# A change to a kernel

A Trainium2 kernel in Tile for eight cores. Each change is traced through the code before it is run; then its result is given, and at the end why.

## The inputs

From the reference program:

~~~python
kernel_name = 'mk_decoder_preln_d1_seqx_r4_3567b8'
~~~

The reference program's inputs, by name, type and shape, before any split over the cores:

~~~text
x: bfloat16 [64, 256, 256]
ctx_1024: bfloat16 [64, 120, 256]
L0_attn_W: bfloat16 [768, 256]
L0_attn_b: bfloat16 [768]
L0_xattn_Wq: bfloat16 [256, 256]
L0_xattn_Wkv: bfloat16 [32, 256]
L0_xattn_Wc: bfloat16 [256, 256]
L0_ffn_W_router: bfloat16 [256, 4]
L0_ffn_W1: bfloat16 [4, 256, 1024]
L0_ffn_b1: bfloat16 [4, 1024]
L0_ffn_Wo: bfloat16 [1024, 256]
L0_ffn_bo: bfloat16 [256]
L0_ffn_ln_gamma: bfloat16 [256]
L0_ffn_ln_beta: bfloat16 [256]
~~~

## The kernel

This version passes the check below. Parts that the changes do not touch are left out, as marked.

~~~python
from concourse import bass, mybir
from concourse.masks import make_identity
from concourse.kernels.custom_comms.mesh import tile_mesh_allgather_device
BF = mybir.dt.bfloat16
F32 = mybir.dt.float32
ALU = mybir.AluOpType
ACTF = mybir.ActivationFunctionType
AX = mybir.AxisListType
GROUPS = [list(range(8))]
NB = 8
M = 120
SCALE = 0.25
NEG = -1.0e30
SORTED = (4, 2, 2)
FIRST = [sum(SORTED[:g]) for g in range(3)]
GROUP = [g for g, n in enumerate(SORTED) for _ in range(n)]
TILES = [n * 2 + 3 for n in SORTED]
CAP = [n * 256 for n in SORTED]
I32 = mybir.dt.int32
U32 = mybir.dt.uint32
LIMIT_SELF = 3600.0 / 540
LIMIT_CROSS = 3600.0 * 16 / 270
def input_shard_spec():
    return {}
class Consts:
    pass
def load_consts(tc, nc, ins, cp, wp):
    c = Consts()
    c.ident = cp.tile([128, 128], BF, name="ident")
    make_identity(nc, c.ident[:])
    raw = [wp.tile([128, 2, 1024], BF, tag=f"raw{i}", name=f"raw{i}") for i in range(2)]
# ... lines 32 to 34 left out
    brow = wp.tile([1, 512], BF, name="brow")
# ... lines 36 to 44 left out
    c.wr = cp.tile([128, 2, 4], BF, name="wr")
    c.rows = raw[1][0:1, 1280:1792].rearrange("p (a c) -> p a c", c=256)
    c.bo = cp.tile([1, 256], BF, name="bo")
    c.wo = cp.tile([128, 8, 256], BF, name="wo")
    c.ones = cp.tile([128, 256], BF, name="ones")
    nc.vector.memset(c.ones[:], 1.0)
    c.kz = [cp.tile([128, 2, 8, 256], BF, name=f"kz{i}") for i in range(3)]
    nc.vector.memset(c.kz[0][:], 0.0)
    c.prio = cp.tile([128, 2, 4], F32, name="prio")
    for e in range(4):
        nc.gpsimd.memset(c.prio[:, :, e:e + 1], float(4 - e))
    c.mhalf = cp.tile([128, 2], F32, name="mhalf")
    nc.gpsimd.memset(c.mhalf[:], -0.5)
    c.eps = cp.tile([128, 2], F32, name="eps")
    nc.gpsimd.memset(c.eps[:, 0:1], 1e-5)
    nc.gpsimd.memset(c.eps[:, 1:2], 0.0)
    c.wkeo = cp.tile([128, 2, 2, 4, 32], BF, name="wkeo")
    nc.gpsimd.memset(c.wkeo[:], 0.0)
    return c
def load_late(nc, ins, c):
    nc.sync.dma_start(out=c.wr[:], in_=ins["L0_ffn_W_router"][:, :].rearrange("(k p) e -> p k e", p=128))
    nc.sync.dma_start(out=c.rows[:, 0, :], in_=ins["L0_ffn_ln_gamma"][:].unsqueeze(0))
    nc.sync.dma_start(out=c.rows[:, 1, :], in_=ins["L0_ffn_ln_beta"][:].unsqueeze(0))
    nc.sync.dma_start(out=c.bo[0:1, :], in_=ins["L0_ffn_bo"][:].unsqueeze(0))
    nc.sync.dma_start(out=c.wo[:], in_=ins["L0_ffn_Wo"][:, :].rearrange("(i p) o -> p i o", p=128))
def transposed_weight(nc, ps, c, dst, src, lo, hi, act=False):
    for i in range(lo, hi):
        pt = ps.tile([128, 2, 128], BF, tag="mm", name="wt_ps")
        for k in range(2):
            nc.tensor.transpose(pt[:, k, :], src[:, i, k * 128:(k + 1) * 128], c.ident[:])
        if act and i % 2:
            nc.scalar.copy(out=dst[:, :, i * 128:(i + 1) * 128], in_=pt[:])
        else:
            nc.vector.tensor_copy(out=dst[:, :, i * 128:(i + 1) * 128], in_=pt[:])
def prep_biases(nc, cp, ps, c):
    c.wT = cp.tile([128, 2, 768], BF, name="wT")
    c.bqv = cp.tile([128, 2], F32, name="bqv")
    pt = ps.tile([128, 2, 1], F32, tag="mm", name="bq_ps")
    for i in range(2):
        nc.tensor.matmul(pt[:, i, :], lhsT=c.brow[:, i * 128:(i + 1) * 128], rhs=c.ones[0:1, 0:1], start=True, stop=True)
    nc.vector.tensor_copy(out=c.bqv[:], in_=pt[:, :, 0])
    c.bvb = cp.tile([128, 2, 256], F32, name="bvb")
    pb = ps.tile([128, 2, 256], F32, tag="mm", name="bv_ps")
    for j in range(2):
        nc.tensor.matmul(pb[:, j, :], lhsT=c.ones[0:1, 0:128], rhs=c.brow[:, 256:512], start=True, stop=True)
    nc.vector.tensor_copy(out=c.bvb[:], in_=pb[:])
def prep_xattn_weights(nc, cp, ps, c):
    c.wqT = cp.tile([128, 2, 256], BF, name="wqT")
    transposed_weight(nc, ps, c, c.wqT, c.wq_raw, 0, 2)
    c.wcT = cp.tile([128, 2, 256], BF, name="wcT")
    transposed_weight(nc, ps, c, c.wcT, c.wc_raw, 0, 2)
    c.wkvT = cp.tile([128, 2, 32], BF, name="wkvT")
    pt = ps.tile([128, 2, 32], BF, tag="mm", name="wkvt_ps")
# ... lines 98 to 104 left out
def prep_late(nc, cp, ps, c):
    c.gb = cp.tile([128, 2, 256], F32, name="gb")
    gps = ps.tile([128, 2, 256], F32, tag="mm", name="gb_ps")
    nc.tensor.matmul(gps[:], lhsT=c.ones[0:1, 0:128], rhs=c.rows, start=True, stop=True)
    nc.vector.tensor_copy(out=c.gb[:], in_=gps[:])
    c.bob = cp.tile([128, 256], F32, name="bob")
    bps = ps.tile([128, 256], F32, tag="mm", name="bo_ps")
    nc.tensor.matmul(bps[:], lhsT=c.ones[0:1, 0:128], rhs=c.bo[:], start=True, stop=True)
    nc.vector.tensor_copy(out=c.bob[:], in_=bps[:])
def ln_stats(nc, wk, x, tag):
    st = wk.tile([128, 2, 6], F32, tag=tag + "st", name="ln_st")
    mv = wk.tile([128, 2, 2], F32, tag=tag + "mv", name="ln_mv")
    for j in range(2):
        nc.vector.bn_stats(out=st[:, j, :], in_=x[:, j, :])
        nc.vector.bn_aggr(out=mv[:, j, :], in_=st[:, j, :])
    return mv
def rstd_act(nc, wk, c, mv, tag, ret=False):
    r = wk.tile([128, 2], F32, tag=tag + "rs", name="rs")
    nc.scalar.activation(out=r[:], in_=mv[:, :, 1], func=ACTF.Ln, bias=c.eps[:, 0:1])
    last = nc.scalar.activation(out=r[:], in_=r[:], func=ACTF.Exp, scale=-0.5)
    return (r, last) if ret else r
def rstd_pool(nc, wk, c, mv, eps, tag):
    r = wk.tile([128, 2], F32, tag=tag + "rs", name="rs")
    nc.vector.tensor_scalar(out=r[:], in0=mv[:, :, 1], scalar1=eps, scalar2=None, op0=ALU.add)
    nc.gpsimd.tensor_tensor(out=r[:], in0=r[:], in1=c.mhalf[:], op=ALU.pow)
    return r
def ln_apply(eng, x, mv, r, out):
    for j in range(2):
        eng.tensor_scalar(out=out[:, j, :], in0=x[:, j, :], scalar1=mv[:, j, 0:1], scalar2=r[:, j:j + 1],
                          op0=ALU.subtract, op1=ALU.mult)
def transpose_tokens(nc, wk, ps, c, src, tag, bufs=None):
    pt = ps.tile([128, 2, 256], BF, tag="mm", name="tt_ps")
    for j in range(2):
        for k in range(2):
            nc.tensor.transpose(pt[:, k, j * 128:(j + 1) * 128], src[:, j, k * 128:(k + 1) * 128], c.ident[:])
    dst = wk.tile([128, 2, 256], BF, tag=tag, name=tag, bufs=bufs)
    nc.vector.tensor_copy(out=dst[:], in_=pt[:])
    return dst
def normalize_half(nc, wk, pv, out):
    r = wk.tile([128, 2, 8, 1], F32, tag="nh_r", name="nh_r")
    nc.vector.reciprocal(out=r[:], in_=pv[:, :, :, 16:17])
    nc.vector.tensor_tensor(out=out.rearrange("p j (h d) -> p j h d", h=8), in0=pv[:, :, :, 0:16],
                            in1=r[:].to_broadcast([128, 2, 8, 16]), op=ALU.mult)
class Phase1:
    def __init__(self, nc, wk, pst, ps, c, xin, cin, x1, x2, st):
        self.nc, self.wk, self.pst, self.ps, self.c = nc, wk, pst, ps, c
        self.xin, self.cin, self.x1, self.x2, self.st = xin, cin, x1, x2, st
        self.d = [{} for _ in range(NB)]
        self.steps = []
    def at(self, slot, prio, fn, *a):
        self.steps.append((slot, prio, len(self.steps), fn, a))
    def plan(self):
        for b in range(NB):
            t = 12 * b
            if b > 0:
                offs = (1, 2, 3, 4, 5, 6, 8) if b == 1 else (t - 20, t - 19, t - 15, t - 14, t - 12, t - 10, t - 9)
                fns = (self.p_stats, self.p_rstd, self.p_apply, self.p_trans, self.p_q, self.p_k, self.p_v)
                for o, fn in zip(offs, fns):
                    self.at(o, 5, fn, b)
            for m in range(2):
                for i in range(4):
                    s0 = t + 6 * m + i
                    self.at(s0 - 1, 0, self.a_s, b, m, i)
                    self.at(s0, 1, self.a_exp, b, m, i)
                    self.at(s0 + (2.5 if i == 3 else 2), 2, self.a_pv, b, m, i)
                self.at(t + 6 * m + 6, 3, self.a_norm, b, m)
            u = t + 12
            self.at(t + 7, 6, self.ctx_kvt, b)
            self.at(t + 10, 6, self.ctx_mk, b)
            o = (1, 2, 2.5, 3, 4, 5, 6.5) if b == NB - 1 else (1, 2, 3, 4.5, 5.5, 6.5, 9)
            self.at(u + o[0], 4, self.b_stats, b)
            self.at(u + o[1], 4, self.b_rstd, b)
# ... lines 177 to 180 left out
            self.at(u + o[6], 3, self.b_count, b)
            s1, sm, w = (8, 2, u + 13) if b == NB - 1 else (10, 6, u + 20)
            for m in range(2):
                for i in range(2):
# ... lines 185 to 187 left out
                    self.at(s0 + 1, 2, self.l_pv, b, m, i)
                self.at(u + s1 + sm * m + (2 if sm == 2 else 3), 3, self.l_norm, b, m)
            if b == NB - 1:
                o = (0, 1, 1.3, 1.6, 1.9, 2.5, 3.6, 4.6)
            else:
                o = (0, 1, 2, 3, 4) + ((5.5, 7.5, 9) if b == NB - 2 else (8, 10, 12))
            fns = (self.o_trans, self.o_proj, self.r_stats, self.r_rstd, self.r_apply, self.r_trans, self.r_logits,
                   self.r_place)
            for k, fn in enumerate(fns):
                self.at(w + o[k], 4 if k < 6 else 9, fn, b)
    def run(self):
        for _, _, _, fn, a in sorted(self.steps, key=lambda e: e[:3]):
            fn(*a)
    def p_stats(self, b):
        self.d[b]["mv"] = ln_stats(self.nc, self.wk, self.xin[b], "a")
    def p_rstd(self, b):
        self.d[b]["r"] = rstd_act(self.nc, self.wk, self.c, self.d[b]["mv"], "a")
    def p_apply(self, b):
        d = self.d[b]
        d["xn"] = self.wk.tile([128, 2, 256], BF, tag="xna", name="xna", bufs=2)
        ln_apply(self.nc.vector, self.xin[b], d["mv"], d["r"], d["xn"])
    def p_trans(self, b):
        d = self.d[b]
        d["xnT"] = transpose_tokens(self.nc, self.wk, self.ps, self.c, d["xn"], "xnTa", 2)
    def p_q(self, b):
        self.p_qk(b, 0)
    def p_k(self, b):
        self.p_qk(b, 1)
    def p_qk(self, b, which):
        nc, c, d = self.nc, self.c, self.d[b]
        xnT = d["xnT"]
        pq = self.ps.tile([128, 2, 256], F32, tag="mm", name="pq")
# ... lines 220 to 224 left out
        if which == 0:
            d["q"] = self.wk.tile([128, 2, 256], BF, tag="qT", name="qT")
            nc.vector.tensor_tensor(out=d["q"][:], in0=pq[:], in1=c.bqv[:].unsqueeze(2).to_broadcast([128, 2, 256]),
                                    op=ALU.add)
        else:
            kz = d["kz"] = c.kz[b % 3]
            kT = self.wk.tile([128, 2, 256], BF, tag="kT", name="kT", bufs=2)
            nc.vector.tensor_copy(out=kT[:], in_=pq[:])
            for h in range(8):
                eng = nc.scalar if b == 0 and h % 2 else nc.sync
                eng.dma_start(out=kz[16 * h:16 * h + 16, :, h, :], in_=kT[16 * h:16 * h + 16, :, :])
    def p_v(self, b):
        nc, c, d = self.nc, self.c, self.d[b]
        xnT = d["xnT"]
        v = d["v"] = self.wk.tile([128, 2, 16, 17], BF, tag="v", name="v")
        nc.gpsimd.memset(v[:, :, :, 16:17], 1.0)
        pvv = self.ps.tile([128, 2, 256], F32, tag="mm", name="pvv")
        for s in range(2):
            for k in range(2):
                nc.tensor.matmul(pvv[:, s, :], lhsT=xnT[:, k, s * 128:(s + 1) * 128], rhs=c.wT[:, k, 512:768],
                                 start=(k == 0), stop=(k == 1))
        nc.vector.tensor_tensor(out=v[:, :, :, 0:16], in0=pvv[:].rearrange("p s (h d) -> p s h d", h=16),
                                in1=c.bvb[:].rearrange("p s (h d) -> p s h d", h=16), op=ALU.add)
    def a_s(self, b, m, i):
        nc, d = self.nc, self.d[b]
        kz, q = d["kz"], d["q"]
        sp = d["sp", m, i] = self.ps.tile([128, 2, 512], F32, tag="S", name="sp")
        for e in range(2):
            h = i * 2 + e
            nc.tensor.matmul(sp[:, e, 128:384], lhsT=kz[:, m, h, 0:128], rhs=q[:, m, 0:256], start=True, stop=True)
            nc.tensor.matmul(sp[:, e, 0:128], lhsT=kz[:, m, h, 128:256], rhs=q[:, m, 128:256], start=True, stop=True)
    def a_exp(self, b, m, i):
        nc, d = self.nc, self.d[b]
        sp = d.pop(("sp", m, i))
        pT = d["pT", m, i] = self.wk.tile([128, 2, 3, 128], BF, tag="pT", name="pT", bufs=5)
        nc.scalar.activation(out=pT[:].rearrange("p h b t -> p h (b t)"), in_=sp[:, :, 0:384], func=ACTF.Exp,
                             scale=SCALE)
        nc.gpsimd.affine_select(out=pT[:, :, 0:2, :], in_=pT[:, :, 0:2, :], pattern=[[0, 2], [0, 2], [1, 128]],
                                compare_op=ALU.is_ge, fill=0.0, base=0, channel_multiplier=-1)
    def a_pv(self, b, m, i):
        nc, d = self.nc, self.d[b]
        if i == 0:
            d["pva"] = self.ps.tile([128, 2, 8, 17], F32, tag="pv", name="pva")
        pv, v = d["pva"], d["v"]
        pT = d.pop(("pT", m, i))
        for gi in range(2):
            hl = i * 2 + gi
            h = m * 8 + hl
            nc.tensor.matmul(pv[:, 0, hl, :], lhsT=pT[:, gi, 1, :], rhs=v[:, 0, h, :], start=True, stop=True)
            nc.tensor.matmul(pv[:, 1, hl, :], lhsT=pT[:, gi, 2, :], rhs=v[:, 0, h, :], start=True, stop=False)
            nc.tensor.matmul(pv[:, 1, hl, :], lhsT=pT[:, gi, 0, :], rhs=v[:, 1, h, :], start=False, stop=True)
    def a_norm(self, b, m):
        nc, d = self.nc, self.d[b]
        at = self.wk.tile([128, 2, 128], F32, tag="at", name="at", bufs=2)
        normalize_half(nc, self.wk, d["pva"], at[:])
        if m == 0:
            self.x1[b] = self.wk.tile([128, 2, 256], F32, tag="x1", name="x1", bufs=4)
        cs = slice(m * 128, m * 128 + 128)
        nc.gpsimd.tensor_tensor(out=self.x1[b][:, :, cs], in0=at[:], in1=self.xin[b][:, :, cs], op=ALU.add)
    def ctx_kvt(self, b):
        nc, c, d, ctx = self.nc, self.c, self.d[b], self.cin[:, b, :]
        pt = self.ps.tile([128, 2, M], BF, tag="mm", name="ct_ps")
        for k in range(2):
            nc.tensor.transpose(pt[:, k, :], ctx[:, k * 128:(k + 1) * 128], c.ident[0:M, 0:M])
        d["kvT"] = self.wk.tile([128, 2, M], BF, tag="kvT", name="kvT")
        nc.vector.tensor_copy(out=d["kvT"][:], in_=pt[:])
    def ctx_mk(self, b):
        nc, c, d = self.nc, self.c, self.d[b]
        kvT = d["kvT"]
        mk = d["mk"] = self.wk.tile([128, 2, M], BF, tag="mk", name="mk")
        pm = self.ps.tile([128, 2 * M + 16], F32, tag="mm", name="mk_ps")
# ... lines 296 to 304 left out
        d["vx"] = self.wk.tile([M, 17], F32, tag="vx", name="vx")
        nc.gpsimd.memset(d["vx"][:, 16:17], 1.0)
        nc.vector.tensor_copy(out=d["vx"][:, 0:16], in_=pm[0:M, 2 * M:2 * M + 16])
    def b_stats(self, b):
        self.d[b]["mv"] = ln_stats(self.nc, self.wk, self.x1[b], "b")
    def b_rstd(self, b):
        self.d[b]["r"] = rstd_act(self.nc, self.wk, self.c, self.d[b]["mv"], "b")
    def b_apply(self, b):
        d = self.d[b]
        d["xn"] = self.wk.tile([128, 2, 256], BF, tag="xnb", name="xnb", bufs=2)
        ln_apply(self.nc.vector, self.x1[b], d["mv"], d["r"], d["xn"])
    def b_trans(self, b):
        d = self.d[b]
        d["xnT"] = transpose_tokens(self.nc, self.wk, self.ps, self.c, d["xn"], "xnTb")
    def b_q(self, b):
        nc, c, d = self.nc, self.c, self.d[b]
        xnT = d["xnT"]
        pq = self.ps.tile([128, 2, 256], F32, tag="mm", name="pq2")
        for m in range(2):
            for k in range(2):
                nc.tensor.matmul(pq[:, m, :], lhsT=c.wqT[:, k, m * 128:(m + 1) * 128], rhs=xnT[:, k, :],
                                 start=(k == 0), stop=(k == 1))
        d["qT"] = self.wk.tile([128, 2, 256], BF, tag="qT2", name="qT2")
        nc.scalar.copy(out=d["qT"][:], in_=pq[:])
    def b_pick(self, b):
        nc, wk, d = self.nc, self.wk, self.d[b]
        qT, kvT = d["qT"], d["kvT"]
        sc = self.ps.tile([128, 2, M], F32, tag="mm", name="sc")
# ... lines 333 to 336 left out
        mx = wk.tile([128, 2, 1], F32, tag="xmx", name="xmx")
        nc.vector.reduce_max(out=mx[:], in_=sc[:], axis=AX.X)
        oh = d["oh"] = wk.tile([128, 2, M], BF, tag="xoh", name="xoh")
        nc.vector.tensor_tensor(out=oh[:], in0=sc[:], in1=mx[:].to_broadcast([128, 2, M]), op=ALU.is_equal)
        nm = wk.tile([128, 2, 1], F32, tag="xnm", name="xnm")
        nc.vector.reduce_sum(out=nm[:], in_=oh[:], axis=AX.X)
        nrb = d["nrb"] = wk.tile([128, 2, 1], BF, tag="xnrb", name="xnrb")
        with nc.allow_low_precision(reason="1/ties is a reciprocal of a small integer"):
            nc.vector.reciprocal(out=nrb[:], in_=nm[:])
    def b_count(self, b):
        nc, d = self.nc, self.d[b]
        cn = self.ps.tile([M, 1], F32, tag="mm", name="cn")
        for j in range(2):
            nc.tensor.matmul(cn[:], lhsT=d["oh"][:, j, :], rhs=d["nrb"][:, j, :], start=(j == 0), stop=(j == 1))
        d["vc"] = self.wk.tile([M, 17], BF, tag="vc", name="vc")
        nc.vector.tensor_scalar(out=d["vc"][:], in0=d["vx"][:], scalar1=cn[:], scalar2=None, op0=ALU.mult)
    def l_s(self, b, m, i):
        nc, d = self.nc, self.d[b]
        sp = d["lp", m, i] = self.ps.tile([M, 2, 2, 256], F32, tag="S", name="lp")
        for eo in range(2):
            for gi in range(2):
                rows = slice(32 * (i * 2 + gi), 32 * (i * 2 + gi) + 32)
                nc.tensor.matmul(sp[:, gi, eo, :], lhsT=d["mk"][rows, eo, :], rhs=d["qT"][rows, m, :], start=True,
                                 stop=True)
    def l_exp(self, b, m, i):
        nc, d = self.nc, self.d[b]
        sp = d.pop(("lp", m, i))
        pT = d["pX", m, i] = self.wk.tile([M, 4, 256], BF, tag="pX", name="pX")
        self.last = nc.scalar.activation(out=pT[:].rearrange("p h t -> p (h t)"), in_=sp[:].rearrange("p a b t -> p (a b t)"),
                             func=ACTF.Exp, scale=SCALE)
    def l_pv(self, b, m, i):
        nc, d = self.nc, self.d[b]
        if i == 0:
            d["pvb"] = self.ps.tile([128, 2, 8, 17], F32, tag="pv", name="pvb")
        pT = d.pop(("pX", m, i))
        for hh in range(4):
            for j in range(2):
                nc.tensor.matmul(d["pvb"][:, j, i * 4 + hh, :], lhsT=pT[:, hh, j * 128:(j + 1) * 128], rhs=d["vc"][:],
                                 start=True, stop=True)
    def l_norm(self, b, m):
        d = self.d[b]
        if m == 0:
            d["ao"] = self.wk.tile([128, 2, 256], BF, tag="ao", name="ao", bufs=2)
        normalize_half(self.nc, self.wk, d["pvb"], d["ao"][:, :, m * 128:m * 128 + 128])
    def o_trans(self, b):
        d = self.d[b]
        d["aoT"] = transpose_tokens(self.nc, self.wk, self.ps, self.c, d["ao"], "aoT", 2)
    def o_proj(self, b):
        nc, c, d = self.nc, self.c, self.d[b]
        py = self.ps.tile([128, 2, 256], F32, tag="mm", name="py")
        for j in range(2):
            for k in range(2):
                nc.tensor.matmul(py[:, j, :], lhsT=d["aoT"][:, k, j * 128:(j + 1) * 128], rhs=c.wcT[:, k, :],
                                 start=(k == 0), stop=(k == 1))
        self.x2[b] = self.wk.tile([128, 2, 256], F32, tag="x2", name="x2", bufs=NB)
        nc.vector.tensor_tensor(out=self.x2[b][:], in0=py[:], in1=self.x1[b][:], op=ALU.add)
    def r_stats(self, b):
        self.d[b]["mv"] = ln_stats(self.nc, self.wk, self.x2[b], "c")
    def r_rstd(self, b):
        self.d[b]["r"] = rstd_pool(self.nc, self.wk, self.c, self.d[b]["mv"], 1e-5, "c")
    def r_apply(self, b):
        d = self.d[b]
        d["xn3"] = self.wk.tile([128, 2, 256], BF, tag="xn3", name="xn3", bufs=3)
        ln_apply(self.nc.vector, self.x2[b], d["mv"], d["r"], d["xn3"])
    def r_trans(self, b):
        d = self.d[b]
        d["xnT3"] = transpose_tokens(self.nc, self.wk, self.ps, self.c, d["xn3"], "xnTc", 2)
    def r_logits(self, b):
        nc, wk, ps, c, d = self.nc, self.wk, self.ps, self.c, self.d[b]
        xn, xnT = d["xn3"], d["xnT3"]
        lg = ps.tile([128, 2, 4], F32, tag="mm", name="lg")
# ... lines 408 to 411 left out
        mx = wk.tile([128, 2, 1], F32, tag="rmx", name="rmx")
        nc.vector.reduce_max(out=mx[:], in_=lg[:], axis=AX.X)
        eq = wk.tile([128, 2, 4], F32, tag="req", name="req")
# ... lines 415 to 420 left out
    def r_place(self, b):
        self.moe.place(b, self.d[b]["xn3"])
class Moe:
    def __init__(self, tc, nc, ins, cp, wp, dp, wk, ps, c, x2, last, share):
        self.tc, self.nc, self.ins, self.wp, self.wk, self.ps, self.c = tc, nc, ins, wp, wk, ps, c
        self.x2, self.last, self.share = x2, last, share
        G = range(len(SORTED))
        self.xs = [dp.tile([4 * CAP[g], 256], BF, name=f"xs{g}") for g in G]
        self.ys = [dp.tile([TILES[g] * 128, 256], F32, name=f"ys{g}") for g in G]
        self.oh = [cp.tile([128, 2 * SORTED[g], 4], BF, name=f"moh{g}") for g in G]
        self.run = [cp.tile([128, 2 * SORTED[g] + 1, 4], BF, name=f"mrun{g}") for g in G]
        self.pos = [cp.tile([128, 2 * SORTED[g]], F32, name=f"mpos{g}") for g in G]
        self.idx = [cp.tile([128, 2 * SORTED[g]], I32, name=f"midx{g}") for g in G]
        self.gix = [cp.tile([128, 2 * SORTED[g]], I32, name=f"mgix{g}") for g in G]
        self.tab = [cp.tile([1, TILES[g]], I32, name=f"mtab{g}") for g in G]
        self.tri = cp.tile([128, 128], BF, name="mtri")
        self.one = cp.tile([128, 128], BF, name="mone")
        self.ebase = [cp.tile([128, 4], F32, name=f"mebase{g}") for g in G]
        self.tio = cp.tile([128, max(TILES)], F32, name="mtio")
        self.brow = cp.tile([4, 1024], BF, name="mbrow")
        self.bcol = cp.tile([128, 4, 8], F32, name="mbcol")
        self.bias = [cp.tile([128, TILES[g], 8], F32, name=f"mbias{g}") for g in G]
        self.zero = cp.tile([128, 256], BF, name="mzero")
        self.sent = [[] for _ in G]
        self.t = [[{} for _ in range(TILES[g])] for g in G]
    def setup(self):
# ... lines 447 to 459 left out
    def bias_columns(self):
        nc = self.nc
        pt = self.ps.tile([128, 8, 4], BF, tag="mm", name="b1_ps")
        for i in range(8):
            nc.tensor.transpose(pt[:, i, :], self.brow[:, i * 128:i * 128 + 128], self.c.ident[0:4, 0:4])
        col = self.wk.tile([128, 4, 8], F32, tag="bcol", name="bcol", bufs=1)
        nc.vector.tensor_copy(out=col[:].rearrange("p e i -> p i e"), in_=pt[:])
        nc.vector.tensor_copy(out=self.bcol[:, 0, :], in_=col[:, 0, :])
        nc.vector.tensor_tensor(out=self.bcol[:, 1:4, :], in0=col[:, 1:4, :], in1=col[:, 0:3, :], op=ALU.subtract)
    def blank(self, g):
        rows = self.xs[g][:, :].rearrange("(n p) c -> p n c", p=128)
        n = 4 * CAP[g] // 128
        self.nc.sync.dma_start(out=rows, in_=self.zero[:].unsqueeze(1).to_broadcast([128, n, 256]))
    def onehot(self, b):
        j = 2 * (b - FIRST[GROUP[b]])
        return self.oh[GROUP[b]][:, j:j + 2, :]
    def count(self, b):
        g = GROUP[b]
        for j in range(2 * (b - FIRST[g]), 2 * (b - FIRST[g]) + 2):
            self.nc.gpsimd.tensor_tensor(out=self.run[g][:, j + 1, :], in0=self.run[g][:, j, :],
                                         in1=self.oh[g][:, j, :], op=ALU.add)
    def place(self, b, xn):
        nc, g = self.nc, GROUP[b]
        j0 = 2 * (b - FIRST[g])
        pr = self.ps.tile([128, 2, 4], F32, tag="mm", name="pr")
# ... lines 485 to 487 left out
        r = self.wk.tile([128, 2, 4], F32, tag="mr", name="mr")
# ... lines 489 to 492 left out
        for j in range(2):
            s = nc.gpsimd.indirect_dma_start(
                out=self.xs[g][:, :], out_offset=bass.IndirectOffsetOnAxis(
                    ap=self.idx[g][:, j0 + j:j0 + j + 1].bitcast(U32), axis=0),
                in_=xn[:, j, :], in_offset=None)
            for e in self.sent[g]:
                self.tc.declare_no_dep(s.ins, e, reason="every token has a row of its own")
            self.sent[g].append(s.ins)
    def route(self, g):
        nc, wk, n2, nt = self.nc, self.wk, 2 * SORTED[g], TILES[g]
        pc = self.ps.tile([128, 4], F32, tag="mm", name="pc")
        nc.tensor.matmul(pc[:], lhsT=self.one[:], rhs=self.run[g][:, n2, :], start=True, stop=True)
        n = wk.tile([128, 4], I32, tag=f"rn{g}", name="rn", bufs=1)
        nc.vector.tensor_scalar(out=n[:], in0=pc[:], scalar1=127.0, scalar2=None, op0=ALU.add)
        nc.vector.tensor_single_scalar(n[:], n[:], 7, op=ALU.arith_shift_right)
        t = wk.tile([128, 4], F32, tag=f"rt{g}", name="rt", bufs=1)
        nc.vector.tensor_copy(out=t[:], in_=n[:])
        cu = wk.tile([128, 5], F32, tag=f"rc{g}", name="rc", bufs=1)
# ... lines 511 to 513 left out
        w = wk.tile([128, 4], F32, tag=f"rw{g}", name="rw", bufs=1)
        nc.vector.tensor_scalar(out=w[:], in0=t[:], scalar1=-128.0, scalar2=float(CAP[g]), op0=ALU.mult, op1=ALU.add)
        row = wk.tile([128, nt], F32, tag=f"rr{g}", name="rr", bufs=1)
        bias = self.bias[g]
        nc.vector.tensor_copy(out=bias[:], in_=self.bcol[:, 0:1, :].to_broadcast([128, nt, 8]))
        nc.vector.tensor_scalar(out=row[:], in0=self.tio[:, 0:nt], scalar1=128.0, scalar2=None, op0=ALU.mult)
        m = wk.tile([128, nt], F32, tag=f"rm{g}", name="rm", bufs=2)
        v = wk.tile([128, nt, 8], F32, tag=f"rv{g}", name="rv", bufs=2)
        for e in range(3):
            nc.vector.tensor_scalar(out=m[:], in0=self.tio[:, 0:nt], scalar1=cu[:, e + 1:e + 2], scalar2=None, op0=ALU.is_ge)
            nc.vector.scalar_tensor_tensor(out=row[:], in0=m[:], scalar=w[:, e:e + 1], in1=row[:], op0=ALU.mult,
                                           op1=ALU.add)
            nc.vector.tensor_tensor(out=v[:], in0=m[:].unsqueeze(2).to_broadcast([128, nt, 8]),
                                    in1=self.bcol[:, e + 1:e + 2, :].to_broadcast([128, nt, 8]), op=ALU.mult)
            nc.vector.tensor_tensor(out=bias[:], in0=bias[:], in1=v[:], op=ALU.add)
        nc.vector.tensor_scalar(out=self.tab[g][:], in0=row[0:1, :], scalar1=float(4 * CAP[g] - 128), scalar2=None, op0=ALU.min)
        d = wk.tile([128, 4], F32, tag=f"rd{g}", name="rd", bufs=1)
        nc.vector.scalar_tensor_tensor(out=d[:], in0=cu[:, 0:4], scalar=128.0, in1=self.ebase[g][:], op0=ALU.mult,
                                       op1=ALU.subtract)
        q = wk.tile([128, n2, 4], F32, tag=f"rq{g}", name="rq", bufs=1)
        nc.vector.tensor_tensor(out=q[:], in0=self.oh[g][:], in1=d[:].unsqueeze(1).to_broadcast([128, n2, 4]),
                                op=ALU.mult)
        o = wk.tile([128, n2], F32, tag=f"ro{g}", name="ro", bufs=1)
        nc.vector.reduce_sum(out=o[:], in_=q[:], axis=AX.X)
        nc.vector.tensor_tensor(out=self.gix[g][:], in0=o[:], in1=self.pos[g][:], op=ALU.add)
    def load(self, g, t):
        nc, wk, d = self.nc, self.wk, self.t[g][t]
        row = nc.values_load(self.tab[g][0:1, t:t + 1], engines=[mybir.EngineType.SP], min_val=0, max_val=4 * CAP[g] - 128)
        e = row // CAP[g]
        d["xt"] = wk.tile([128, 256], BF, tag="xt", name="xt", bufs=13)
        nc.sync.dma_start(out=d["xt"][:], in_=self.xs[g][bass.ds(row, 128), :])
        n = self.loads = getattr(self, "loads", -1) + 1
        pool, tag = (wk, "mw") if n % 4 < 2 else (self.wp, f"raw{n % 4 - 2}")
        d["w"] = pool.tile([128, 2, 1024], BF, tag=tag, name="mw", bufs=2 if pool is wk else 1)
        nc.sync.dma_start(out=d["w"][:],
                          in_=self.ins["L0_ffn_W1"][bass.ds(e, 1), :, :].rearrange("e (k p) i -> p (e k) i", p=128))
    def turn(self, g, t):
        nc, wk, c, d = self.nc, self.wk, self.c, self.t[g][t]
        pt = self.ps.tile([128, 2, 128], BF, tag="mm", name="xs_ps")
        for k in range(2):
            nc.tensor.transpose(pt[:, k, :], d["xt"][:, k * 128:(k + 1) * 128], c.ident[:])
        d["x"] = wk.tile([128, 2, 128], BF, tag="xsT", name="xsT", bufs=3)
        nc.vector.tensor_copy(out=d["x"][:], in_=pt[:])
    def hidden(self, g, t, early):
        nc, wk, c, d = self.nc, self.wk, self.c, self.t[g][t]
        x = d["x"]
        ph = self.ps.tile([128, 8, 128], F32, tag="S", name="ph")
# ... lines 561 to 564 left out
        hp = d["hp"] = wk.tile([128, 8, 128], BF, tag="hp", name="hp", bufs=11)
        bias = self.bias[g][:, t, :]
        if early:
            nc.scalar.copy(out=hp[:], in_=ph[:])
            nc.gpsimd.tensor_tensor(out=hp[:], in0=hp[:], in1=bias.unsqueeze(2).to_broadcast([128, 8, 128]), op=ALU.add)
        else:
            with self.tc.issue_after(self.last().ins):
                for i in range(8):
                    nc.scalar.activation(out=hp[:, i, :], in_=ph[:, i, :], func=ACTF.Gelu, bias=bias[:, i:i + 1])
    def late_gelu(self, g, t):
        hp = self.t[g][t]["hp"]
        with self.tc.issue_after(self.last().ins):
            self.nc.scalar.activation(out=hp[:], in_=hp[:], func=ACTF.Gelu)
    def out(self, g, t):
        nc, wk, c, d = self.nc, self.wk, self.c, self.t[g][t]
        py = self.ps.tile([128, 1, 256], F32, tag="pv", name="fy")
        for i in range(8):
            nc.tensor.matmul(py[:, 0, :], lhsT=d["hp"][:, i, :], rhs=c.wo[:, i, :], start=(i == 0), stop=(i == 7))
        xb = wk.tile([128, 256], F32, tag="xb", name="xb", bufs=2)
        nc.gpsimd.tensor_tensor(out=xb[:], in0=d["xt"][:], in1=c.bob[:], op=ALU.add)
        z = d["z"] = wk.tile([128, 256], F32, tag="z", name="z", bufs=5)
        nc.vector.tensor_tensor(out=z[:], in0=py[:, 0, :], in1=xb[:], op=ALU.add)
        st = wk.tile([128, 6], F32, tag="zst", name="zst")
        mv = d["mv"] = wk.tile([128, 2], F32, tag="zmv", name="zmv")
        nc.vector.bn_stats(out=st[:], in_=z[:])
        nc.vector.bn_aggr(out=mv[:], in_=st[:])
        r = d["r"] = wk.tile([128, 1], F32, tag="zr", name="zr")
        nc.vector.tensor_scalar(out=r[:], in0=mv[:, 1:2], scalar1=1e-12, scalar2=None, op0=ALU.add)
        nc.gpsimd.tensor_tensor(out=r[:], in0=r[:], in1=c.mhalf[:, 0:1], op=ALU.pow)
    def norm(self, g, t):
        nc, c, d = self.nc, self.c, self.t[g][t]
        z, mv, r = d["z"], d["mv"], d["r"]
        nc.vector.scalar_tensor_tensor(out=z[:], in0=z[:], scalar=mv[:, 0:1], in1=c.gb[:, 0, :], op0=ALU.subtract,
                                       op1=ALU.mult)
        nc.vector.tensor_scalar(out=z[:], in0=z[:], scalar1=r[:], scalar2=None, op0=ALU.mult)
        nc.gpsimd.dma_start(out=self.ys[g][t * 128:t * 128 + 128, :], in_=z[:])
    def beta(self, b):
        x2 = self.x2[b]
        self.nc.gpsimd.tensor_tensor(out=x2[:], in0=x2[:], in1=self.c.gb[:, 1:2, :].to_broadcast([128, 2, 256]),
                                     op=ALU.add)
    def final(self, b):
        nc, wk, g = self.nc, self.wk, GROUP[b]
        j0 = 2 * (b - FIRST[g])
        y = wk.tile([128, 2, 256], F32, tag="yg", name="yg", bufs=2)
        for j in range(2):
            nc.gpsimd.indirect_dma_start(
                out=y[:, j, :], out_offset=None, in_=self.ys[g][:, :],
                in_offset=bass.IndirectOffsetOnAxis(ap=self.gix[g][:, j0 + j:j0 + j + 1].bitcast(U32), axis=0))
        xo = wk.tile([128, 2, 256], BF, tag="xo", name="xo", bufs=2)
        nc.vector.tensor_tensor(out=xo[:], in0=y[:], in1=self.x2[b][:], op=ALU.add)
        self.share(b, xo)
def slow_layer_norm(nc, wk, c, x, out, eps, tag):
    st = wk.tile([128, 2, 6], F32, tag="ln_st", name="ln_st")
    mv = wk.tile([128, 2, 2], F32, tag="ln_mv", name="ln_mv")
    for j in range(2):
        nc.vector.bn_stats(out=st[:, j, :], in_=x[:, j, :])
        nc.vector.bn_aggr(out=mv[:, j, :], in_=st[:, j, :])
    rs = wk.tile([128, 2], F32, tag="ln_rs", name="ln_rs")
    nc.gpsimd.tensor_scalar(out=rs[:], in0=mv[:, :, 1], scalar1=eps, scalar2=None, op0=ALU.add)
    nc.gpsimd.tensor_tensor(out=rs[:], in0=rs[:], in1=c.mhalf[:], op=ALU.pow)
    for j in range(2):
        nc.vector.tensor_scalar(out=out[:, j, :], in0=x[:, j, :], scalar1=mv[:, j, 0:1], scalar2=rs[:, j:j + 1],
                                op0=ALU.subtract, op1=ALU.mult)
def slow_normalize_heads(nc, wk, pv, out):
    r = wk.tile([128, 16, 1], F32, tag="nh_r", name="nh_r")
    nc.vector.reciprocal(out=r[:], in_=pv[:, :, 16:17])
    nc.vector.tensor_tensor(out=out.rearrange("p (h d) -> p h d", h=16), in0=pv[:, :, 0:16],
                            in1=r[:].to_broadcast([128, 16, 16]), op=ALU.mult)
def slow_softmax_rows(nc, wk, ps, c, s_ps, n, tag):
    mx = wk.tile([128, 1], F32, tag="sm_mx", name="sm_mx")
    nc.vector.reduce_max(out=mx[:], in_=s_ps[:, 0:n], axis=AX.X)
    nb = wk.tile([128, 1], F32, tag="sm_nb", name="sm_nb")
    nc.vector.tensor_scalar(out=nb[:], in0=mx[:], scalar1=-SCALE, scalar2=None, op0=ALU.mult)
    p = wk.tile([128, 256], BF, tag="sm_p", name="sm_p")
    nc.scalar.activation(out=p[:, 0:n], in_=s_ps[:, 0:n], func=ACTF.Exp, bias=nb[:], scale=SCALE)
    return p
def slow_self_attn(nc, wk, ps, c, x, x1):
    xn = wk.tile([128, 2, 256], BF, tag="xn", name="xn")
    slow_layer_norm(nc, wk, c, x, xn, 1e-5, "a")
    xnT = transpose_tokens(nc, wk, ps, c, xn, "xnT")
    qT = wk.tile([128, 2, 256], BF, tag="qT", name="qT")
    kE = wk.tile([128, 2, 256], BF, tag="kE", name="kE")
    kO = wk.tile([128, 2, 256], BF, tag="kO", name="kO")
    for which in range(2):
        pq = ps.tile([128, 2, 256], F32, tag="mm", name="pq")
# ... lines 650 to 654 left out
        if which == 0:
            nc.vector.tensor_tensor(out=qT[:], in0=pq[:], in1=c.bqv[:].unsqueeze(2).to_broadcast([128, 2, 256]),
                                    op=ALU.add)
        else:
            nc.vector.tensor_scalar(out=kE[:], in0=pq[:], scalar1=c.me[:], scalar2=None, op0=ALU.mult)
            nc.vector.tensor_scalar(out=kO[:], in0=pq[:], scalar1=c.mo[:], scalar2=None, op0=ALU.mult)
    v = wk.tile([128, 2, 16, 17], BF, tag="v", name="v")
    nc.gpsimd.memset(v[:, :, :, 16:17], 1.0)
    pvv = ps.tile([128, 2, 256], F32, tag="mm", name="pvv")
# ... lines 664 to 669 left out
    pv = [ps.tile([128, 16, 17], F32, tag="pv", name=f"pv{j}") for j in range(2)]
    for hp in range(8):
        m, g = hp // 4, hp % 4
        rows = slice(32 * g, 32 * g + 32)
        pT = wk.tile([128, 2, 3, 128], BF, tag="pT", name="pT")
        for eo in range(2):
            kk = kE if eo == 0 else kO
            for j in range(2):
                n = 128 * (j + 1)
                sp = ps.tile([128, 512], F32, tag="S", name="spt")
# ... lines 680 to 683 left out
                pt = ps.tile([128, 2, 128], BF, tag="mm", name="pt_ps")
# ... lines 685 to 696 left out
    for j in range(2):
        at = wk.tile([128, 256], F32, tag="at", name="at")
        slow_normalize_heads(nc, wk, pv[j], at[:])
        nc.gpsimd.tensor_tensor(out=x1[:, j, :], in0=at[:], in1=x[:, j, :], op=ALU.add)
def slow_ctx_prep(nc, wk, ps, c, ctx):
    pt = ps.tile([128, 2, M], BF, tag="mm", name="ct_ps")
    for k in range(2):
        nc.tensor.transpose(pt[:, k, :], ctx[:, k * 128:(k + 1) * 128], c.ident[0:M, 0:M])
    kvT = wk.tile([128, 2, M], BF, tag="kvT", name="kvT")
    nc.vector.tensor_copy(out=kvT[:], in_=pt[:])
    mk = wk.tile([128, 2, M], BF, tag="mk", name="mk")
    pm = ps.tile([128, 2, M], F32, tag="mm", name="mk_ps")
# ... lines 709 to 713 left out
    vx = wk.tile([M, 17], F32, tag="vx", name="vx")
    nc.gpsimd.memset(vx[:, 16:17], 1.0)
    pm2 = ps.tile([M, 16], F32, tag="mm", name="mv_ps")
# ... lines 717 to 720 left out
def slow_cross_attn(nc, wk, ps, c, x1, x2, prep):
    kvT, mk, vx = prep
    xn = wk.tile([128, 2, 256], BF, tag="xn", name="xn2")
    slow_layer_norm(nc, wk, c, x1, xn, 1e-5, "b")
    xnT = transpose_tokens(nc, wk, ps, c, xn, "xnT")
    pq = ps.tile([128, 2, 256], F32, tag="mm", name="pq2")
# ... lines 727 to 730 left out
    qT = wk.tile([128, 2, 256], BF, tag="qT2", name="qT2")
    nc.vector.tensor_copy(out=qT[:], in_=pq[:])
    sc = ps.tile([128, 2, M], F32, tag="mm", name="sc")
# ... lines 734 to 737 left out
    mx = wk.tile([128, 2, 1], F32, tag="xmx", name="xmx")
    nc.vector.reduce_max(out=mx[:], in_=sc[:], axis=AX.X)
    oh = wk.tile([128, 2, M], BF, tag="xoh", name="xoh")
    nc.vector.tensor_tensor(out=oh[:], in0=sc[:], in1=mx[:].to_broadcast([128, 2, M]), op=ALU.is_equal)
    nm = wk.tile([128, 2, 1], F32, tag="xnm", name="xnm")
    nc.vector.reduce_sum(out=nm[:], in_=oh[:], axis=AX.X)
    nr = wk.tile([128, 2, 1], F32, tag="xnr", name="xnr")
    nc.vector.reciprocal(out=nr[:], in_=nm[:])
    nrb = wk.tile([128, 2, 1], BF, tag="xnrb", name="xnrb")
    nc.vector.tensor_copy(out=nrb[:], in_=nr[:])
    cn = ps.tile([M, 1], F32, tag="mm", name="cn")
    for j in range(2):
        nc.tensor.matmul(cn[:], lhsT=oh[:, j, :], rhs=nrb[:, j, :], start=(j == 0), stop=(j == 1))
    vc = wk.tile([M, 17], BF, tag="vc", name="vc")
    nc.vector.tensor_scalar(out=vc[:], in0=vx[:], scalar1=cn[:], scalar2=None, op0=ALU.mult)
    cr = ps.tile([1, M], F32, tag="mm", name="cr")
    for j in range(2):
        nc.tensor.matmul(cr[:], lhsT=nrb[:, j, :], rhs=oh[:, j, :], start=(j == 0), stop=(j == 1))
    pen = wk.tile([1, M], BF, tag="pen", name="pen")
    nc.vector.tensor_scalar(out=pen[:], in0=cr[:], scalar1=0.0, scalar2=NEG, op0=ALU.is_equal, op1=ALU.mult)
    pp = ps.tile([128, M], F32, tag="mm", name="pen_ps")
    nc.tensor.matmul(pp[:], lhsT=c.ones[0:1, 0:128], rhs=pen[:], start=True, stop=True)
    penb = wk.tile([128, M], F32, tag="penb", name="penb")
    nc.vector.tensor_copy(out=penb[:], in_=pp[:])
    pv = [ps.tile([128, 16, 17], F32, tag="pv", name=f"xpv{j}") for j in range(2)]
    for hq in range(4):
        m = hq // 2
        pT = wk.tile([M, 4, 256], BF, tag="pX", name="pX")
        for hh in range(4):
            g = (hq % 2) * 2 + hh // 2
            rows = slice(32 * g, 32 * g + 32)
            for j in range(2):
                sp = ps.tile([128, 512], F32, tag="S", name="lpt")
# ... lines 771 to 774 left out
                pt = ps.tile([M, 128], BF, tag="mm", name="px_ps")
# ... lines 776 to 781 left out
    ao = wk.tile([128, 2, 256], BF, tag="ao", name="ao", bufs=2)
# ... lines 783 to 785 left out
    py = ps.tile([128, 2, 256], F32, tag="mm", name="py")
# ... lines 787 to 791 left out
def slow_ffn_dense(nc, wk, ps, c, x2, xo):
    xn = wk.tile([128, 2, 256], BF, tag="xn3", name="xn3")
    slow_layer_norm(nc, wk, c, x2, xn, 1e-5, "c")
    xnT = transpose_tokens(nc, wk, ps, c, xn, "xnT")
    lg = ps.tile([128, 2, 4], F32, tag="mm", name="lg")
# ... lines 797 to 800 left out
    mx = wk.tile([128, 2, 1], F32, tag="rmx", name="rmx")
    nc.vector.reduce_max(out=mx[:], in_=lg[:], axis=AX.X)
    eq = wk.tile([128, 2, 4], F32, tag="req", name="req")
# ... lines 804 to 806 left out
    oh = wk.tile([128, 2, 4], F32, tag="roh", name="roh")
    nc.vector.tensor_tensor(out=oh[:], in0=eq[:], in1=mx[:].to_broadcast([128, 2, 4]), op=ALU.is_equal)
    ohb = wk.tile([128, 2, 4], BF, tag="rohb", name="rohb")
    nc.vector.tensor_copy(out=ohb[:], in_=oh[:])
    pt = ps.tile([4, 256], BF, tag="mm", name="oht_ps")
    for j in range(2):
        nc.tensor.transpose(pt[:, j * 128:(j + 1) * 128], ohb[:, j, :], c.ident[:])
    ohT = wk.tile([4, 256], BF, tag="ohT", name="ohT")
    nc.vector.tensor_copy(out=ohT[:], in_=pt[:])
    xmT = wk.tile([128, 4, 2, 256], BF, tag="xmT", name="xmT")
    for j in range(2):
        xm = wk.tile([128, 4, 256], BF, tag="xm", name="xm")
# ... lines 819 to 821 left out
        pt = ps.tile([128, 8, 128], BF, tag="mm", name="xm_ps")
# ... lines 823 to 827 left out
    hT = wk.tile([128, 8, 256], BF, tag="hT", name="hT")
    for i2 in range(4):
        ph = ps.tile([128, 2, 256], F32, tag="S", name="ph")
# ... lines 831 to 838 left out
    py = ps.tile([128, 2, 256], F32, tag="mm", name="fy")
# ... lines 840 to 844 left out
    y = wk.tile([128, 2, 256], F32, tag="y", name="y")
    nc.vector.tensor_tensor(out=y[:], in0=py[:], in1=xn[:], op=ALU.add)
    z = wk.tile([128, 2, 256], F32, tag="z", name="z")
# ... lines 848 to 853 left out
def slow_path(tc, nc, ins, x, ctx, out, c):
# ... lines 855 to 858 left out
    ):
        c.w1 = sc.tile([128, 4, 2, 1024], BF, name="w1")
        for e in range(4):
            nc.sync.dma_start(out=c.w1[:, e, :, :], in_=ins["L0_ffn_W1"][e, :, :].rearrange("(k p) i -> p k i", p=128))
        c.b1 = sc.tile([4, 1024], BF, name="b1")
        nc.sync.dma_start(out=c.b1[:], in_=ins["L0_ffn_b1"][:, :])
        pidx = sc.tile([128, 1], mybir.dt.int32, name="pidx")
        nc.gpsimd.iota(pidx[:], pattern=[[0, 1]], base=0, channel_multiplier=1)
        podd = sc.tile([128, 1], mybir.dt.int32, name="podd")
        nc.vector.tensor_single_scalar(podd[:], pidx[:], 16, op=ALU.bitwise_and)
        c.mo = sc.tile([128, 1], F32, name="mo")
        nc.vector.tensor_scalar(out=c.mo[:], in0=podd[:], scalar1=1.0 / 16, scalar2=None, op0=ALU.mult)
        c.me = sc.tile([128, 1], F32, name="me")
        nc.vector.tensor_scalar(out=c.me[:], in0=podd[:], scalar1=-1.0 / 16, scalar2=1.0, op0=ALU.mult, op1=ALU.add)
        c.triadd = sc.tile([128, 128], F32, name="triadd")
# ... lines 874 to 876 left out
        with tc.For_i(0, 64, 1) as i:
            xb = wk.tile([128, 2, 256], BF, name="xb")
            nc.sync.dma_start(out=xb[:], in_=x[bass.ds(i, 1), :, :].rearrange("b (j p) c -> p (b j) c", p=128))
            cb = wk.tile([M, 256], BF, name="cb")
            nc.sync.dma_start(out=cb[:], in_=ctx[bass.ds(i, 1), :, :].rearrange("b m c -> m (b c)"))
            x1 = wk.tile([128, 2, 256], F32, name="sx1")
            x2 = wk.tile([128, 2, 256], F32, name="sx2")
            xo = wk.tile([128, 2, 256], BF, name="sxo")
# ... lines 885 to 889 left out
class Bound:
    def __init__(self, nc, cp, wk, ps, c):
        self.nc, self.cp, self.wk, self.ps, self.c = nc, cp, wk, ps, c
        self.sums = cp.tile([128, 4, 2], F32, name="bsums")
        self.sq = cp.tile([16, NB, M], BF, name="mksq")
        self.k2 = cp.tile([1, 2], F32, name="k2")
        self.bd = cp.tile([128, 128], F32, name="bd")
    def corners(self):
        nc = self.nc
        self.e = e = self.wk.tile([8, 128], BF, tag="be", name="be", bufs=1)
        nc.gpsimd.memset(e[:], 1.0)
        nc.gpsimd.affine_select(out=e[:], in_=e[:], pattern=[[1, 128]], compare_op=ALU.is_ge, fill=0.0, base=0,
                                channel_multiplier=-16)
        nc.gpsimd.affine_select(out=e[:], in_=e[:], pattern=[[-1, 128]], compare_op=ALU.is_ge, fill=0.0, base=15,
                                channel_multiplier=16)
    def blocks(self):
        nc, e = self.nc, self.e
        pb = self.ps.tile([128, 128], F32, tag="mm", name="bd_ps")
        nc.tensor.matmul(pb[:], lhsT=e[:], rhs=e[:], start=True, stop=True)
        nc.vector.tensor_copy(out=self.bd[:], in_=pb[:])
    def gram(self, i):
# ... lines 911 to 913 left out
        g = self.ps.tile([128, 2, 128], F32, tag="mm", name="gram")
# ... lines 915 to 918 left out
        t = self.wk.tile([128, 2, 128], F32, tag="bt", name="bt", bufs=1)
# ... lines 920 to 922 left out
    def keys(self, half):
        nc = self.nc
        p = self.ps.tile([1, 4, M], F32, tag="mm", name="k2_ps")
        nc.tensor.matmul(p[:], lhsT=self.c.ones[0:16, 0:1], rhs=self.sq[:, half * 4:half * 4 + 4, :], start=True,
                         stop=True)
        nc.vector.reduce_max(out=self.k2[:, half:half + 1], in_=p[:].rearrange("p b m -> p (b m)"), axis=AX.X)
    def fold(self):
        nc, wk, c = self.nc, self.wk, self.c
        nc.vector.tensor_copy(out=self.sums[:, 3, :], in_=c.bqv[:])
        r = wk.tile([128, 4, 1], BF, tag="br", name="br", bufs=1)
        nc.vector.reduce_max(out=r[:], in_=self.sums[:], axis=AX.X, apply_absolute_value=True)
        p = self.ps.tile([1, 4, 128], F32, tag="mm", name="br_ps")
        for i in range(4):
            nc.tensor.matmul(p[:, i, :], lhsT=r[:, i, :], rhs=c.ident[:], start=True, stop=True)
        m = self.m = wk.tile([1, 4, 1], F32, tag="bm", name="bm", bufs=1)
        nc.vector.reduce_max(out=m[:], in_=p[:], axis=AX.X)
    def decide(self, flag):
# ... lines 940 to 945 left out
        k = wk.tile([1, 1], F32, tag="bk", name="bk", bufs=1)
# ... lines 947 to 953 left out
def kernel(tc, ins, outs):
    nc = tc.nc
    x, ctx, out = ins["x"], ins["ctx_1024"], outs[0]
    pid = nc.partition_id()
    with tc.sbuf_pool(name="const", bufs=1) as cp:
        c, flags = fast_path(tc, nc, ins, x, ctx, out, pid, cp)
        top = cp.tile([128, 1], F32, name="top")
        nc.vector.reduce_max(out=top[:], in_=flags[:].rearrange("p r f -> p (r f)"), axis=AX.X)
        topi = cp.tile([128, 1], mybir.dt.int32, name="topi")
        nc.vector.tensor_copy(out=topi[:], in_=top[:])
        unsafe = nc.values_load(topi[0:1, 0:1], min_val=0, max_val=1)
        with tc.If(unsafe > 0):
            slow_path(tc, nc, ins, x, ctx, out, c)
def fast_path(tc, nc, ins, x, ctx, out, pid, cp):
    with (
# ... lines 969 to 972 left out
        tc.tile_pool(name="rows", bufs=1, space=bass.MemoryType.DRAM) as dp,
    ):
        nc.scalar.preload_act_table_set("natural_log_exp_and_others")
        xin = [cp.tile([128, 2, 256], BF, name=f"xin{b}") for b in range(NB)]
        def load_x(b):
            nc.sync.dma_start(out=xin[b][:], in_=x[bass.ds(pid * NB + b, 1), :, :].rearrange("b (j p) c -> p (b j) c", p=128))
        load_x(0)
        c = load_consts(tc, nc, ins, cp, wp)
        load_x(1)
        cin = cp.tile([M, NB, 256], BF, name="cin")
        nc.sync.dma_start(out=cin[:], in_=ctx[bass.ds(pid * NB, NB), :, :].rearrange("b m c -> m b c"))
        for b in range(2, NB):
            load_x(b)
        load_late(nc, ins, c)
        x1 = [None] * NB
        x2 = [None] * NB
        rr, rh = ([[] for _ in range(NB)] for _ in range(2))
        ph = Phase1(nc, wk, pst, ps, c, xin, cin, x1, x2, rr)
        o = out.rearrange("(r b) (j p) c -> b p r j c", b=NB, p=128)
        kz3 = cp.tile([128, 2, 8, 256], BF, name="kz3")
        landed = [None] * NB
        def share(b, xo):
            buf = (c.kz + [kz3])[b % 4]
            every = landed[b] = buf[:].rearrange("p m h t -> p (m h t)").rearrange("p (r f) -> p r f", r=8)
            tile_mesh_allgather_device(tc, every, xo[:].rearrange("p j c -> p (j c)"), "R p f -> S p R f",
                                       replica_groups=GROUPS, stream=b % 4)
        def store(b):
            for j in range(2):
                nc.sync.dma_start(out=o[b, :, :, j, :], in_=landed[b][:, :, j * 256:(j + 1) * 256])
        ph.bound = bound = Bound(nc, cp, wk, ps, c)
        flag = cp.tile([128, 8], BF, name="flag")
        flags = cp.tile([128, 8, 8], BF, name="flags")
        def check():
            bound.decide(flag)
            tile_mesh_allgather_device(tc, flags[:], flag[:], "R p f -> S p R f", replica_groups=GROUPS, stream=4)
        ph.moe = moe = Moe(tc, nc, ins, cp, wp, dp, wk, ps, c, x2, lambda: ph.last, share)
        with tc.manual_schedule(engines={mybir.EngineType.PE, mybir.EngineType.SP}):
            with tc.high_priority():
                ph.p_stats(0)
                ph.p_rstd(0)
# ... lines 1013 to 1024 left out
            ph.at(3, 9, prep_late, nc, cp, ps, c)
            ph.at(2, 9, moe.setup)
            nc.sync.dma_start(out=moe.brow[:], in_=ins["L0_ffn_b1"][:, :])
            ph.at(14, 9, moe.bias_columns)
            for g in range(3):
                ph.at((6, 20, 26)[g], 9, moe.blank, g)
            n = 12 * NB
            ph.at(81, 9, moe.route, 0)
            for t in range(TILES[0]):
                ph.at(83 + t if t < 4 else n - 4.5 + t, 9, moe.load, 0, t)
                ph.at(n - 2 + t, 8, moe.turn, 0, t)
                ph.at(n - 1 + t, 8, moe.hidden, 0, t, True)
                ph.at(n + 13, 8, moe.late_gelu, 0, t)
                ph.at(n + 13 + 0.35 * t, 8, moe.out, 0, t)
                ph.at(n + 13.4 + 0.35 * t, 8, moe.norm, 0, t)
            ph.at(104.5, 9, moe.route, 1)
            z = n + 18
            ph.at(z, 9, moe.route, 2)
            for g, f in ((1, n + 15.2), (2, n + 22)):
                for t in range(TILES[g]):
                    ph.at(106.6 + 0.1 * t if g == 1 else z + 0.2 + 0.01 * t, 9, moe.load, g, t)
                    ph.at(f - 0.7 + 0.9 * t, 7, moe.turn, g, t)
                    ph.at(f + 0.9 * t, 8, moe.hidden, g, t, False)
                    ph.at(f + 1.85 + 0.9 * t, 8, moe.out, g, t)
                    ph.at(f + 2.75 + 0.9 * t, 8, moe.norm, g, t)
            for b in range(NB):
                g = GROUP[b]
                ph.at((n + 17, n + 20, n + 23)[g], 9, moe.beta, b)
                ph.at((n + 17.5, n + 24, n + 31)[g], 9, moe.final, b)
                ph.at((n + 18.1, n + 26, n + 32)[g], 9, store, b)
            ph.at(0, 9, bound.corners)
# ... lines 1056 to 1065 left out
~~~

## The check

Each version is built for the chip and then run in the instruction-level simulator with its race detector on. The run must end, and the outputs must be finite and agree with the reference within bounds. A version can fail by a data race, a semaphore race, a deadlock, NaN or inf, wrong values, a read of memory that it has not written, or a refusal by the build. The simulator fills memory that was never written with NaN and refuses most reads of bytes that still belong to an earlier tile. Tile gives a tile its slot at its first write; tiles of one tag take their slots in the order in which the code first writes them, while other ready work may be reordered; a deadlock over slots is found when the kernel is built.

## Change 1, to the kernel above

~~~diff
--- before.py
+++ after.py
@@ -194,7 +194,10 @@
             fns = (self.o_trans, self.o_proj, self.r_stats, self.r_rstd, self.r_apply, self.r_trans, self.r_logits,
                    self.r_place)
             for k, fn in enumerate(fns):
-                self.at(w + o[k], 4 if k < 6 else 9, fn, b)
+                self.at(w + o[k], 4 if k < 6 else 9, self.first if b == NB - 1 else fn, *((fn, b) if b == NB - 1 else (b,)))
+    def first(self, fn, *a):
+        with self.moe.tc.high_priority():
+            fn(*a)
     def run(self):
         for _, _, _, fn, a in sorted(self.steps, key=lambda e: e[:3]):
             fn(*a)
@@ -1039,11 +1042,11 @@
                 ph.at(n + 13.4 + 0.35 * t, 8, moe.norm, 0, t)
             ph.at(104.5, 9, moe.route, 1)
             z = n + 18
-            ph.at(z, 9, moe.route, 2)
+            ph.at(z, 9, ph.first, moe.route, 2)
             for g, f in ((1, n + 15.2), (2, n + 22)):
                 for t in range(TILES[g]):
                     ph.at(106.6 + 0.1 * t if g == 1 else z + 0.2 + 0.01 * t, 9, moe.load, g, t)
-                    ph.at(f - 0.7 + 0.9 * t, 7, moe.turn, g, t)
+                    ph.at(f - 0.7 + 0.9 * t, 7, ph.first, moe.turn, g, t)
                     ph.at(f + 0.9 * t, 8, moe.hidden, g, t, False)
                     ph.at(f + 1.85 + 0.9 * t, 8, moe.out, g, t)
                     ph.at(f + 2.75 + 0.9 * t, 8, moe.norm, g, t)
@@ -1051,7 +1054,7 @@
                 g = GROUP[b]
                 ph.at((n + 17, n + 20, n + 23)[g], 9, moe.beta, b)
                 ph.at((n + 17.5, n + 24, n + 31)[g], 9, moe.final, b)
-                ph.at((n + 18.1, n + 26, n + 32)[g], 9, store, b)
+                ph.at((n + 18.235 + 0.01 * b, n + 26, n + 32)[g], 9, store, b)
             ph.at(0, 9, bound.corners)
             ph.at(16, 9, bound.blocks)
             for i in range(3):
~~~

### Trace

1. The hunks, in order.
- `plan`/`first`: the eight o_/r_ steps of b = 7 go through `first`, which wraps them in `high_priority()`. Tags touched: mm, aoT, x2, the "c" stats, xn3, xnTc and the router tiles. Slots stay the same.
- `route, 2`: same wrapper, same slot 114.
- `moe.turn`, groups 1 and 2: same wrapper; tags mm and xsT.
- Stores of b = 0..3: slot 114.1 becomes 114.235, 114.245, 114.255, 114.265. This alters SP order only; the buffers are kz0..2 and kz3.

2. Does the Python bind? For b = 7 the call is `self.at(slot, prio, self.first, fn, 7)`, so `a = (fn, 7)` and `fn(*a)` in `run` gives `first(fn, 7)`. For other b the star yields `(b,)`. `self.moe.tc` is read only when a step runs; `ph.moe = moe = Moe(tc, ...)` precedes the schedule, and `Moe.__init__` stores `self.tc`. No attribute named `first` is printed elsewhere. Closed.

3. Emission order: the sort key is `(slot, prio, index)`. Only the four stores change slot; the wrapped steps are emitted where they were. Their readers and writers are therefore recorded in the same dependency order.

4. SP order after the change. n = 96, z = 114, and TILES[2] = 7 gives loads at 114.20 to 114.26. The order is load 0, 1, 2, 3, store 0, load 4, store 1, load 5, store 2, load 6, store 3. SP is in `manual_schedule`, so that order holds. Can a load in front of a store wait on that store?

5. Slots of those loads. Counter n runs 0..10 for group 0, 11..17 for group 1 and 18..24 for group 2.
- n = 18 (raw0) needs n = 14, hidden(1,3) at 113.9.
- n = 19 (raw1) needs n = 15, hidden(1,4) at 114.8.
- n = 20 and 21 (mw, 2 bufs) need 16 and 17, hidden(1,5) at 115.7 and hidden(1,6) at 116.6.
- n = 22 needs 18, hidden(2,0) at 118; n = 23 needs hidden(2,1) at 118.9; n = 24 needs hidden(2,2) at 119.8.
- xt has 13 bufs: n = 24 needs tile 11, last read in out(1,0) at 113.05; n = 18 needs tile 5, from group 0.

So store 1 now follows hidden(2,0), store 2 follows hidden(2,1), and store 3 follows hidden(2,2).

6. Does hidden(2,0..2) need a store? It reads xsT from turn(2,t), the weights just loaded, and the bias from route(2). Its S slot is freed by the gelu. PE work before 119.8 includes group 1's turn/hidden/out, whose pv slots are freed by the DVE add into z; z is freed by the pool DMA into ys. None of these printed lines reads `landed` or writes a kz buffer. Part of `hidden` is left out; its printed operands include no kz.

7. Who does wait on stores? `share(b)` reuses `b % 4`: share(4) overwrites kz0 after store 0, share(5) needs store 1, share(6) store 2, share(7) store 3. Finals 4 and 5 are at 120, and 6 and 7 at 127, all emitted after the last hidden in step 5. The chain load 4 → store 1 → share(5) goes forward only, with no edge back to hidden(2,0). The moved stores also remain before those shares in emission (114.265 < 120), so the overwrite of each buffer is recorded against its earlier reader.

8. Does store 0 in front of load 4 create a cycle? Store 0 needs share(0) at 113.5, which needs group 0's norms (last at 112.9) and the pool gathers. These use group 0 loads already issued. final(0..3) uses xo with 2 bufs, freed by the gather's read, not by store. Its stores are still emitted after their finals (114.235 > 113.5), so `landed[b]` is set. All eight cores run one program, so a peer's share does not depend on a different SP order.

9. High priority: can it take a slot out of turn? PE stays in manual order, so mm is first written in code order. Tiles first written by DVE or the pool (cst, xn3, xsT) keep order within a tag. xsT has 3 bufs; turn(1,3) needs hidden(1,0), emitted at 111.2, before 113.2. xn3 has 3 bufs; b = 7 needs place(4), emitted earlier. A promoted instruction cannot pass its producers, because Tile tracks its dependencies.

10. Undeclared orderings: `declare_no_dep` concerns only scatters of one group to distinct rows. Group 2's b = 6 and 7 may finish in another order without sharing a row. The zeros from `blank(2)` at 26 keep their dependency. PSUM banks and operands are unchanged. Parts of `route` and `r_logits` are left out, but the change edits neither body.

11. The riskiest access is the store of kz1 behind load(2,4). It closes because the slot it awaits is freed by hidden(2,0), whose inputs do not come from any store, while `buf = (c.kz + [kz3])[b % 4]` is reused only at 120 and later. No fault was found; the forecast is a pass, with residual doubt about a slot deadlock in the builder.

Verdict before the run: it passes the check (chance of passing: 83 in 100).

### Result

The version failed with a data race.

~~~text
concourse.bass_interp.WorkerRaceCondition: Worker process crashed during simulation: 1 (exit code 1), 2 (exit code 1), 3 (exit code 1), 4 (exit code 1), 5 (exit code 1), 6 (exit code 1), 7 (exit code 1), 8 (exit code 1)
Worker 1 raised bass_rust.RaceCondition: Single-core race (core 0)
READ(xs2_186) without proper synchronization with prior op WRITE(xs2_186) that updates DMASW1_88 to 64, but this READ only waited on DMASW1_88 >= 48. Both are SDMA packets (numbered per (queue, engine) ring, over the whole run, in the order their producers registered them): prior is packet #25 on SWDGE queue 0 (qPoolDynamic) engine 0; current is packets on HWDGE queue of SP (qSPDynamicHW) engines 0,1,2,3,4,5,6,7,8,9,10,11,12,13,14,15 (#114 on engine 0): different DMA queues, and nothing but a waited semaphore orders packets across queues. Remedy: wait the earlier DMA's semaphore before issuing [cut]
Prior Instruction I-4276 :  PL DMACopy wait:S[DVE_88]>=605 out=[dt.bfloat16@xs2_186_set:[[256, 2048], [1, 256]]] in=[dt.bfloat16@xn3_3836_set:[[512, 128], [1, 256]], dt.uint32@midx2_201_set:[[4, 128], [1, 1]], R[Pool_last_index_4274]] queue=qPoolDynamic mode=Copy oob_is_err=True cce_op=AluOpType.bypass single_packet=False ant_dge_precooked=False  update:S[DMASW1_88]+=16 layer=timed_kernel
Current Instruction I-4494 :  SP DMACopy wait:S[DMASW0_88]>=64 out=[dt.bfloat16@xt_4493_set:[[256, 128], [1, 256]], R64[SP_bcreg0_lo:SP_bcreg0_hi]] in=[dt.bfloat16@xs2_186_set:R[SP_tmp_11042][[256, 128], [1, 256]], R64[SP_bcreg0_lo:SP_bcreg0_hi]] queue=qSPDynamicHW mode=Copy oob_is_err=True cce_op=AluOpType.bypass single_packet=False ant_dge_precooked=True  update:S[DMAHW4_88]+=16 layer=timed_kernel
Prior Instruction Traceback:
File "kernel.py", line 962, in kernel
c, flags = fast_path(tc, nc, ins, x, ctx, out, pid, cp)
File "kernel.py", line 1066, in fast_path
~~~

## Trying a fix

The prior write, I-4276, is a group 2 scatter into xs2 on lane DMASW1_88, raising it to 64; the current read, I-4494, is an SP load from xs2. It waits for DMASW0_88 >= 64 and had seen DMASW1_88 only at 48. The scatters of b = 6 and 7 are mutually unordered through `declare_no_dep`, so a reader that waits on the last recorded one is safe only if the Pool queue issues them in code order. `place(6)` is at 113, `place(7)` at 113.6. The `self.first` wrapper around `r_place` lets the latter overtake. Likely 12 scatters and 11 ys writes come first, numbered 0 to 22; b = 7 takes 23 and 24, and b = 6 takes 25, the message's packet #25, behind the awaited one. The message is cut after its remedy. A repair must restore scatter order; unwrapping `r_place` alone does so without adding a completion wait.

~~~diff
--- before.py
+++ after.py
@@ -195,5 +195,6 @@
                    self.r_place)
             for k, fn in enumerate(fns):
-                self.at(w + o[k], 4 if k < 6 else 9, self.first if b == NB - 1 else fn, *((fn, b) if b == NB - 1 else (b,)))
+                up = b == NB - 1 and k < 7
+                self.at(w + o[k], 4 if k < 6 else 9, self.first if up else fn, *((fn, b) if up else (b,)))
     def first(self, fn, *a):
         with self.moe.tc.high_priority():
~~~

With `r_place` of b = 7 at ordinary priority, its scatters rank behind those of b = 6 again. PE keeps the `pr` matmuls in code order, so the indices of b = 6 should be ready first, and the awaited last scatter then follows all others. No tile or slot is added. The order still rests on priority rather than an edge, and the moved stores could hide a second fault; both risks look moderate. Chance of passing: 80 in 100.

The patched version passed the check.

The run confirms that unwrapping `r_place` of b = 7 is enough, with the stores still moved; it does not show which b wrote I-4276 or the numbers 23 and 24, and nothing was run on a chip. "safe only if the Pool queue issues them in code order" asks too much: the awaited scatter must be issued last. "A repair must restore scatter order" is too strict as well: a load that waited for the completion of every scatter would be safe in any issue order. The patch cures the fault by priority, not by an edge, and gives up one promoted step.

## Why change 1 failed

The Trainium skill's DMA page gives the rule: all 16 engines post a SWDGE DMA's increments, and each lands only after every earlier write from that engine. A full count here therefore covers the writes of the scatters issued earlier on the same queue, and none issued later. Before the change, ordinary priority likely kept the awaited scatter last; the stores at 114.1 were not needed for it. On a chip the load could take rows still zeroed by `blank`: harm, not run.

The trace in hindsight. Step 10 went wrong: "`declare_no_dep` concerns only scatters of one group to distinct rows. Group 2's b = 6 and 7 may finish in another order without sharing a row." It saw the reordering but asked only about writer against writer. The reader `in_=self.xs[g][bass.ds(row, 128), :]` can take rows of both batches, and nobody checked that its waits still covered each scatter.

Step 9 closed with "A promoted instruction cannot pass its producers". True, but the scatters of `place(6)` are no producers of those of `place(7)`: the declaration removed that edge. Step 3's "recorded in the same dependency order" likewise does not show that the waits cover every writer once the issue order changes.

The printed slots 113 and 113.6, the wrapper on b = 7 alone, and the loop over `self.sent[g]` showed the hazard before the run. The slot and load counts of steps 4 to 8 recount correctly. Step 11 named the store of kz1 as the riskiest access, yet the patched version keeps the moved stores and passes. The access that failed was a load's read of `xs2`.

To carry over. When a change can alter the issue order of writers whose mutual edges `declare_no_dep` removes, as a raised priority on some of them can, check that each later reader's waits still cover every one of those writers in the new issue order, and not only those last in code order.
